# A change to a kernel

A Trainium2 kernel in raw Bass. Each change is traced through the code before it is run; then its result is given, and at the end why.

## The inputs

From the reference program:

~~~python
kernel_name = 'mk_decoder_postln_d1_seqx_r4_c392f3'
~~~

The reference program's inputs, by name, type and shape:

~~~text
x: float32 [2, 512, 1024]
ctx_4096: float32 [2, 1024, 1024]
L0_attn_Wq: float32 [1024, 1024]
L0_attn_Wk: float32 [1024, 1024]
L0_attn_Wv: float32 [1024, 1024]
L0_attn_Wo: float32 [1024, 1024]
L0_xattn_x1_scale: float32 [1]
L0_xattn_x1_zp: float32 [1]
L0_xattn_x2_scale: float32 [1]
L0_xattn_x2_zp: float32 [1]
L0_ffn_g_codes: int32 [2752, 1024]
L0_ffn_g_absmax: float32 [2752, 16]
L0_ffn_g_lora_a: float32 [1024, 16]
L0_ffn_g_lora_b: float32 [16, 2752]
L0_ffn_u_codes: int32 [2752, 1024]
L0_ffn_u_absmax: float32 [2752, 16]
L0_ffn_u_lora_a: float32 [1024, 16]
L0_ffn_u_lora_b: float32 [16, 2752]
L0_ffn_d_codes: int32 [1024, 2752]
L0_ffn_d_absmax: float32 [1024, 43]
L0_ffn_d_lora_a: float32 [2752, 16]
L0_ffn_d_lora_b: float32 [16, 1024]
~~~

## The kernel

This version passes the check below. Parts that the changes do not touch are left out, as marked.

~~~python
from contextlib import ExitStack
import numpy as np
import concourse.bass as bass
from concourse import mybir
ALU = mybir.AluOpType
ACT = mybir.ActivationFunctionType
AX_X = mybir.AxisListType.X
F32 = mybir.dt.float32
F32R = mybir.dt.float32r
BF16 = mybir.dt.bfloat16
I32 = mybir.dt.int32
I16 = mybir.dt.int16
P = 128
BANK = 512
B, S, D = 2, 512, 1024
TOK = B * S
TT = TOK // P
# ... lines 18 to 21 left out
PAIRS = HEADS // 2
DFF = 2752
FT = -(-DFF // P)
FP = FT // 2
# ... lines 26 to 39 left out
def weight_split_slots(ctx, nc, name):
    raw = ctx.enter_context(nc.sbuf_tensor(f"{name}_raw", [P, SLOTS, BANK], F32))
    hi = ctx.enter_context(nc.sbuf_tensor(f"{name}_hi", [P, SLOTS, BANK], F32R))
    lo = ctx.enter_context(nc.sbuf_tensor(f"{name}_lo", [P, SLOTS, BANK], F32R))
# ... lines 44 to 48 left out
def qkv_phase(nc, act_hi, act_lo, qkv, xT, w_qkv):
    NPASS = 3 * D // BANK
    with ExitStack() as ctx:
        x_raw = ctx.enter_context(nc.sbuf_tensor("x_raw", [P, 2, TOK], F32))
        w_raw, w_hi, w_lo = weight_split_slots(ctx, nc, "w_qkv")
        acc = ctx.enter_context(nc.psum_tensor("qkv_acc", [P, TT, BANK], F32))
# ... lines 55 to 88 left out
        def _(act):
# ... lines 90 to 94 left out
            def turn(n, last):
# ... lines 96 to 100 left out
                for t in range(0, TT, 2):
                    act.wait_ge(acc_done, n * TT + (t + 1))
                    nc.scalar.activation(qkv[:, t, bass.ds(n * BANK, BANK)], acc[:, t, :], ACT.Copy
# ... lines 104 to 108 left out
        def _(dve):
# ... lines 110 to 116 left out
            def turn(n, last):
# ... lines 118 to 122 left out
                for t in range(1, TT, 2):
                    dve.wait_ge(acc_done, n * TT + (t + 1))
                    nc.vector.tensor_copy(qkv[:, t, bass.ds(n * BANK, BANK)], acc[:, t, :]).then_inc(odd_out, 1)
# ... lines 126 to 151 left out
def attention_phase(nc, act_hi, act_lo, qkv, ident, ident_r, mask_r, rope):
    UB = 2 + 8 * (PAIRS - 1) + 6
    CR = 2
    with ExitStack() as ctx:
        sb = lambda n, s, d=F32: ctx.enter_context(nc.sbuf_tensor(n, s, d))
# ... lines 157 to 172 left out
        score = ps("score", [P, 2, 2, BANK])
        turned = ps("turned", [P, 2, BANK])
# ... lines 175 to 195 left out
        LAST = PAIRS - 1
# ... lines 197 to 200 left out
        def tile_units(b, hp, i):
# ... lines 202 to 204 left out
            return first + ((2 if is_tile(hp, LAST) else 4) + 2 * (i - 2)), [(0,), (1,)]
# ... lines 206 to 214 left out
        def batches(eng, prologue, body):
            with eng.Fori(0, B) as b:
                prologue(b)
                with eng.Fori(0, LAST) as hp:
                    body(b, hp, hp + 1)
                body(b, LAST, None)
# ... lines 221 to 250 left out
        def _(pe):
# ... lines 252 to 273 left out
            def turn_probs(b, hp, i):
                pe.wait_ge(diag_done, step(b, hp, i) + 1 + CR)
                first, units = tile_units(b, hp, i)
                for k, heads in enumerate(units):
                    bank_free(first + k)
                    bank = tile_bank(i, k, heads)
                    for x, h in enumerate(heads):
# ... lines 281 to 321 left out
        def _(act):
# ... lines 323 to 340 left out
            def probs_hi(b, hp, i):
                first, units = tile_units(b, hp, i)
                for k, heads in enumerate(units):
# ... lines 344 to 386 left out
        def _(dve):
# ... lines 388 to 400 left out
                g = step(b, hp, i)
                dve.wait_ge(exp_done, g + 1 + CR)
                nc.vector.reciprocal(inv_sum[:, i % 2], row_sum[:, i]).then_inc(inv_done, 1)
                dve.wait_ge(inv_done, g + 1 + CR)
                nc.vector.tensor_tensor(diag[:, i % 2], ident[:].unsqueeze(1).broadcast_to([P, 2, P]),
                                        inv_sum[:, i % 2].unsqueeze(2).broadcast_to([P, 2, P]), ALU.mult
                                        ).then_inc(diag_done, 1)
            def probs_lo(b, hp, i):
                first, units = tile_units(b, hp, i)
                for k, heads in enumerate(units):
                    dve.wait_ge(unit_hi, first + (k + 1) + CR)
                    part = lambda pt: pt[:, i % 2, 0:i + 1, heads[0]:heads[-1] + 1]
                    nc.vector.tensor_tensor(part(pt_lo), tile_bank(i, k, heads), part(pt_hi).bitcast(F32),
                                            ALU.subtract).then_inc(unit_lo, 1)
            def v_lo_part(b, hp):
                dve.wait_ge(v_hi_done, b * PAIRS + hp + 1 + CR)
                nc.vector.tensor_tensor(v_lo[:], raw(2, b, hp), v_hi[:].bitcast(F32), ALU.subtract
                                        ).then_inc(v_lo_done, 1)
            def out_lo(b, hp):
                dve.wait_ge(out_hi_done, b * PAIRS + hp + 1 + CR)
                for h in range(2):
                    r = slice(h * HD, (h + 1) * HD)
                    part = lambda a: a[r, bass.ds(hp, 1), bass.ds(b * S, S)].rearrange("p a (t q) -> p a t q", t=ST)
                    last = nc.vector.tensor_tensor(part(act_lo), out_ps[r, :, h:h + 1].rearrange("p t a q -> p a t q"),
                                                   part(act_hi).bitcast(F32), ALU.subtract)
                last.then_inc(out_lo_done, 1)
            def prologue(b):
                qk_lo_part(b, 0, 0)
                qk_lo_part(b, 0, 1)
                maxima(b, 0, 0)
                maxima(b, 0, 1)
                diagonal(b, 0, 0)
                v_lo_part(b, 0)
                diagonal(b, 0, 1)
                probs_lo(b, 0, 0)
                maxima(b, 0, 2)
            def body(b, hp, after):
                probs_lo(b, hp, 1)
                diagonal(b, hp, 2)
                maxima(b, hp, 3)
                if after is not None:
                    qk_lo_part(b, after, 0)
                    qk_lo_part(b, after, 1)
                diagonal(b, hp, 3)
                probs_lo(b, hp, 2)
                if after is not None:
                    maxima(b, after, 0)
                probs_lo(b, hp, 3)
                if after is not None:
                    diagonal(b, after, 0)
                    maxima(b, after, 1)
                    diagonal(b, after, 1)
                    probs_lo(b, after, 0)
                    maxima(b, after, 2)
                out_lo(b, hp)
                if after is not None:
                    v_lo_part(b, after)
            batches(dve, prologue, body)
class Chain:
    def __init__(self, eng, sem):
        self.eng, self.sem, self.count = eng, sem, 0
    def __call__(self, ins):
# ... lines 463 to 472 stand in the diff
    v.chain(last)
def inverse_root(nc, v, mv, rstd, var_ready, root_done, tiles, nth):
    var, root, inv, tmp = (rstd[:, i, tiles.start:tiles.stop] for i in (1, 2, 0, 3))
    nc.vector.tensor_scalar(var, mv[:, tiles.start:tiles.stop, 1], EPS, None, ALU.add).then_inc(var_ready, 1)
    v.eng.wait_ge(root_done, nth)
    v.chain(nc.vector.reciprocal(inv, root))
    v.chain(nc.vector.tensor_tensor(tmp, inv, inv, ALU.mult))
    v.chain(nc.vector.tensor_tensor(tmp, tmp, var, ALU.mult))
    v.chain(nc.vector.tensor_scalar(tmp, tmp, -0.5, 1.5, ALU.mult, ALU.add))
    v.chain(nc.vector.tensor_tensor(inv, inv, tmp, ALU.mult))
GROUPS = [range(0, TT // 2), range(TT // 2, TT)]
def root_on_scalar(nc, act, rstd, var_ready, root_done, tiles, nth):
    act.wait_ge(var_ready, nth)
    c = slice(tiles.start, tiles.stop)
    nc.scalar.activation(rstd[:, 2, c], rstd[:, 1, c], ACT.Sqrt).then_inc(root_done, 1)
class Vec:
    def __init__(self, eng, sem):
        self.eng, self.chain = eng, Chain(eng, sem)
def norm_tensors(ctx, nc, name):
    sb = lambda n, s: ctx.enter_context(nc.sbuf_tensor(f"{name}_{n}", s, F32))
    sem = lambda n: ctx.enter_context(nc.semaphore(f"{name}_{n}"))
    return (sb("stats", [P, TT, 2, 6]), sb("mv", [P, TT, 2]), sb("rstd", [P, 4, TT]),
            sem("chain"), sem("var_ready"), sem("root_done"))
def normalize(nc, out, x, mv, rstd, t):
    return nc.vector.tensor_scalar(out, x, mv[:, t, 0:1], rstd[:, 0, t:t + 1], ALU.subtract, ALU.mult)
def output_phase(nc, act_hi, act_lo, x1, ctx_q, x, w_o, ctx_dram, scales, qc):
    NPASS = D // BANK
    NC = B * KT
    with ExitStack() as ctx:
        w_raw = ctx.enter_context(nc.sbuf_tensor("w_o_raw", [P, SLOTS, BANK], F32))
        w_hi = ctx.enter_context(nc.sbuf_tensor("w_o_hi", [P, KT, BANK], F32R))
        w_lo = ctx.enter_context(nc.sbuf_tensor("w_o_lo", [P, KT, BANK], F32R))
        ctx_raw = ctx.enter_context(nc.sbuf_tensor("ctx_raw", [P, 2, NSRC], F32))
        acc = ctx.enter_context(nc.psum_tensor("o_acc", [P, TT, BANK], F32))
        stats, mv, rstd, chain, var_ready, root_done = norm_tensors(ctx, nc, "ln1")
        sem = lambda n: ctx.enter_context(nc.semaphore(n))
        x_landed = sem("o_x_landed")
        scales_landed = sem("scales_landed")
        ctx_landed = [sem(f"ctx_landed{i}") for i in range(2)]
        ctx_done = sem("ctx_done")
        w_landed = [sem(f"o_w_landed{i}") for i in range(SLOTS)]
        w_hi_done = sem("o_w_hi_done")
        w_lo_done = sem("o_w_lo_done")
        w_used = sem("o_w_used")
        acc_done = sem("o_acc_done")
        acc_out = sem("o_acc_out")
        block = ctx.enter_context(nc.Block())
        units = NPASS * KT
        @block.sync
        def _(sp):
            for u in range(units):
                if u >= SLOTS:
                    sp.wait_ge(w_lo_done, u - SLOTS + 1)
                sp.dma_start(w_raw[:, u % SLOTS, :], w_o[u]).then_inc(w_landed[u % SLOTS], 16)
                if u >= SLOTS - 1:
                    for i in range(u - SLOTS + 1, u - SLOTS + 2 if u < units - 1 else NC):
                        if i >= 2:
                            sp.wait_ge(ctx_done, i - 1)
                        sp.dma_start(ctx_raw[:, i % 2], ctx_dram[i]).then_inc(ctx_landed[i % 2], 16)
        @block.gpsimd
        def _(pool):
            for i, s in enumerate(scales):
                pool.dma_start(qc[:, i:i + 1], s.rearrange("(a n) -> a n", a=1).broadcast_to([P, 1])
                               ).then_inc(scales_landed, 16)
            pool.dma_start(x1[:], x.rearrange("(t p) n -> p t n", p=P)).then_inc(x_landed, 16)
        @block.scalar
        def _(act):
            for u in range(units):
                act.wait_ge(w_landed[u % SLOTS], 16 * (u // SLOTS + 1))
                if u >= KT:
                    act.wait_ge(w_used, u - KT + 1)
                nc.scalar.activation(w_hi[:, u % KT, :], w_raw[:, u % SLOTS, :], ACT.Copy).then_inc(w_hi_done, 1)
            for g, tiles in enumerate(GROUPS):
                root_on_scalar(nc, act, rstd, var_ready, root_done, tiles, g + 1)
        @block.vector
        def _(dve):
            v = Vec(dve, chain)
            dve.wait_ge(scales_landed, 64)
            v.chain(nc.vector.reciprocal(qc[:, 4:6], qc[:, 0:4:2]))
            v.chain(nc.vector.tensor_scalar(qc[:, 6:8], qc[:, 1:4:2], -1.0, QMID, ALU.mult, ALU.add))
            v.chain(nc.vector.tensor_tensor(qc[:, 8:9], qc[:, 0:1], qc[:, 2:3], ALU.mult))
            def split(u):
                dve.wait_ge(w_hi_done, u + 1)
                nc.vector.tensor_tensor(w_lo[:, u % KT, :], w_raw[:, u % SLOTS, :],
                                        w_hi[:, u % KT, :].bitcast(F32), ALU.subtract).then_inc(w_lo_done, 1)
            def quantize(i):
                dve.wait_ge(ctx_landed[i % 2], 16 * (i // 2 + 1))
                t = ctx_raw[:, i % 2]
                v.chain(nc.vector.tensor_scalar(t, t, qc[:, 5:6], qc[:, 3:4], ALU.mult, ALU.add))
                v.chain(nc.vector.tensor_scalar(t, t, 0.0, 255.0, ALU.max, ALU.min))
                nc.vector.tensor_scalar(ctx_q[:, i], t, ROUND, ROUND + QMID, ALU.add, ALU.subtract
                                        ).then_inc(ctx_done, 1)
            def add_acc(n, t):
                dve.wait_ge(acc_done, n * TT + t + 1)
                o = x1[:, t, n * BANK:(n + 1) * BANK]
                nc.vector.tensor_tensor(o, o, acc[:, t, :], ALU.add).then_inc(acc_out, 1)
            for u in range(KT):
                split(u)
                if u >= SLOTS:
                    quantize(u - SLOTS)
            dve.wait_ge(x_landed, 16)
            for t in range(TT):
                add_acc(0, t)
            for u in range(KT, units):
                split(u)
                quantize(u - SLOTS)
            for i in range(units - SLOTS, NC):
                quantize(i)
# ... lines 581 to 588 stand in the diff
            v.chain(last)
        @block.tensor
        def _(pe):
            def product(n, kt, t):
                rows = slice(t * P, (t + 1) * P)
                return three_products(nc, acc[:, t, :], act_hi[:, kt, rows], act_lo[:, kt, rows],
                                      w_hi[:, kt, :], w_lo[:, kt, :], kt == 0, kt == KT - 1)
            for kt in range(KT):
                pe.wait_ge(w_lo_done, kt + 1)
                for t in range(TT):
                    last = product(0, kt, t)
                    if kt == KT - 1:
                        last.then_inc(acc_done, 1)
                if kt == KT - 1:
                    pe.wait_ge(acc_done, TT)
                    pe.sem_inc(w_used, 1)
                else:
                    last.then_inc(w_used, 1)
            for kt in range(KT):
                pe.wait_ge(w_lo_done, KT + kt + 1)
                for t in GROUPS[0]:
                    if kt == 0:
                        pe.wait_ge(acc_out, t + 1)
                    last = product(1, kt, t)
                    if kt == KT - 1:
                        last.then_inc(acc_done, 1)
            for t in GROUPS[1]:
                pe.wait_ge(acc_out, t + 1)
                for kt in range(KT):
                    last = product(1, kt, t)
                last.then_inc(acc_done, 1)
def cross_phase(nc, x1, ctx_q, qc, ident, ident_b):
    with ExitStack() as ctx:
        sb = lambda n, s, d=F32: ctx.enter_context(nc.sbuf_tensor(n, s, d))
        sem = lambda n: ctx.enter_context(nc.semaphore(n))
        tmp = sb("q_tmp", [P, 2, D])
        xq = sb("xq", [P, 2, D])
        q1 = sb("q1", [P, 2, D], BF16)
        q1T = sb("q1T", [P, KT, TOK], BF16)
        ones = sb("q_ones", [P, P], BF16)
        col_term = sb("col_term", [P, B, D])
        row_sum = sb("q_row_sum", [P, TT])
        row_term = sb("row_term", [P, TT])
        mid_sum = sb("mid_sum", [P, 1])
        stats, mv, rstd, chain, var_ready, root_done = norm_tensors(ctx, nc, "ln2")
        acc = ctx.enter_context(nc.psum_tensor("x_acc", [P, 2, D], F32))
        turned = ctx.enter_context(nc.psum_tensor("q_turned", [P, 2, KT, P], BF16))
        scaled = sem("q_scaled")
        clamped = sem("q_clamped")
        ones_set = sem("ones_set")
        col_done = sem("col_done")
        col_out = sem("col_out")
        q_done = sem("q_done")
        q_turned = sem("q_turned_done")
        q_copied = sem("q_copied")
        acc_done = sem("x_acc_done")
        acc_out = sem("x_acc_out")
        block = ctx.enter_context(nc.Block())
        def product(pe, t):
            pe.wait_ge(q_copied, t + 1)
            pe.wait_ge(col_out, 2)
            if t >= 2:
                pe.wait_ge(acc_out, t - 1)
            b = t // ST
            for n in range(2):
                for kt in range(KT):
                    last = nc.tensor.matmul(acc[:, t % 2, n * BANK:(n + 1) * BANK], q1T[:, kt, t * P:(t + 1) * P],
                                            ctx_q[:, b * KT + kt, n * BANK:(n + 1) * BANK],
                                            start=kt == 0, stop=kt == KT - 1)
            last.then_inc(acc_done, 1)
        @block.gpsimd
        def _(pool):
            nc.gpsimd.memset(ones[:], 1.0).then_inc(ones_set, 1)
        @block.tensor
        def _(pe):
            pe.wait_ge(ones_set, 1)
            for b in range(B):
                for n in range(2):
                    for kt in range(KT):
                        last = nc.tensor.matmul(acc[:, b, n * BANK:(n + 1) * BANK], ones[:],
                                                ctx_q[:, b * KT + kt, n * BANK:(n + 1) * BANK],
                                                start=kt == 0, stop=kt == KT - 1)
                last.then_inc(col_done, 1)
            for t in range(TT):
                pe.wait_ge(q_done, t + 1)
                if t >= 2:
                    pe.wait_ge(q_copied, t - 1)
                for kt in range(KT):
                    last = nc.tensor.transpose(turned[:, t % 2, kt], q1[:, t % 2, kt * P:(kt + 1) * P], ident_b[:])
                last.then_inc(q_turned, 1)
                if t:
                    product(pe, t - 1)
            product(pe, TT - 1)
        @block.scalar
        def _(act):
            def scale_x(t):
                if t >= 2:
                    act.wait_ge(q_done, t - 1)
                nc.scalar.activation(xq[:, t % 2], x1[:, t], ACT.Identity, scale=qc[:, 4:5]).then_inc(scaled, 1)
            def shift(t):
                act.wait_ge(clamped, t + 1)
                if t >= 2:
                    act.wait_ge(q_turned, t - 1)
                nc.scalar.activation(q1[:, t % 2], xq[:, t % 2], ACT.Copy, bias=-(ROUND + QMID),
                                     accum_out=row_sum[:, t:t + 1]).then_inc(q_done, 1)
            scale_x(0)
            scale_x(1)
            shift(0)
# ... lines 697 to 708 stand in the diff
            for b in range(B):
                dve.wait_ge(col_done, b + 1)
                nc.vector.tensor_scalar(col_term[:, b], acc[:, b], qc[:, 6:7], None, ALU.mult).then_inc(col_out, 1)
            v.chain(nc.vector.tensor_scalar(mid_sum[:], qc[:, 6:7], float(D), None, ALU.mult))
            def quantize(t):
                s = t % 2
                dve.wait_ge(scaled, t + 1)
                v.chain(nc.vector.tensor_scalar(xq[:, s], xq[:, s], qc[:, 1:2], ROUND, ALU.add, ALU.add))
                nc.vector.tensor_scalar(xq[:, s], xq[:, s], ROUND, ROUND + 255.0, ALU.max, ALU.min
                                        ).then_inc(clamped, 1)
            def finish(t):
                dve.wait_ge(q_done, t + 1)
                v.chain(nc.vector.tensor_scalar(row_term[:, t:t + 1], row_sum[:, t:t + 1], mid_sum[:, 0:1],
                                                qc[:, 7:8], ALU.add, ALU.mult))
                dve.wait_ge(acc_done, t + 1)
                y = tmp[:, t % 2]
                nc.vector.scalar_tensor_tensor(out=y, in0=acc[:, t % 2], scalar=row_term[:, t:t + 1],
                                               in1=col_term[:, t // ST], op0=ALU.add, op1=ALU.add
                                               ).then_inc(acc_out, 1)
# ... lines 728 to 736 stand in the diff
                return last
            dve.wait_ge(col_out, 2)
            quantize(0)
# ... lines 740 to 750 stand in the diff
    ST2 = 2 * NL
    C = 2
    LAST = FP - 1
    with ExitStack() as ctx:
        sb = lambda n, s, d=F32: ctx.enter_context(nc.sbuf_tensor(n, s, d))
        ps = lambda n, s: ctx.enter_context(nc.psum_tensor(n, s, F32))
        sem = lambda n: ctx.enter_context(nc.semaphore(n))
        code = sb("code", [P, 2, W], I32)
        neg = sb("neg", [P, 2, W], I16)
        pos = sb("pos", [P, 2, W], I16)
        term = sb("term", [P, 2, 2, W])
        value = sb("value", [P, 2, W])
        weight = sb("weight", [P, 2, W])
        gu_hi = sb("gu_hi", [P, 4, KT, P], F32R)
        gu_lo = sb("gu_lo", [P, 4, KT, P], F32R)
        d_w = sb("d_w", [P, 2, D])
        h = sb("h", [P, 2, TOK])
        b_raw = sb("b_raw", [R6, 2, 2 * P])
        b_split = sb("b_split", [R6, 2, 2 * P], F32R)
        ad_now = sb("ad_now", [P, 2, 2 * R])
        zero = sb("ffn_zero", [P, TT * 2 * R])
        lora_t = sb("lora_t", [R6, TOK], F32R)
        a_raw = sb("a_raw", [P, KT, R2])
        a_split = sb("a_split", [P, KT, 2 * R2], F32R)
        g_ps = ps("g_ps", [P, TOK])
        u_ps = ps("u_ps", [P, TOK])
        y_ps = ps("y_ps", [P, 2, BANK])
        td_ps = ps("td_ps", [P, TT, R2])
        stats, mv, rstd, ln_chain, var_ready, root_done = norm_tensors(ctx, nc, "ln3")
        turned = [t[:].rearrange("p (k n) -> p k n", k=KT) for t in (g_ps, u_ps)]
        t_ps = y_ps[0:2 * R2].rearrange("p a n -> p (a n)")
        t_low, t_sum = h[0:R2, 0], h[0:R2, 1]
        td_rows = term[:, 1, 0, 0:TT * R2].rearrange("p (t r) -> p t r", t=TT)
        td_turned = u_ps[0:R2]
        td = lora_t
        bd_raw = term[0:R6, 0, 0]
        bd_split = gu_hi[0:R6, 0].rearrange("p k n -> p (k n)")
        last_banks = [y_ps[:, 0], y_ps[:, 1], g_ps[:, 0:BANK], g_ps[:, BANK:2 * BANK]]
        td_done = sem("td_done")
        td_rows_done = sem("td_rows_done")
        td_turned_done = sem("td_turned_done")
        td_hi_done = sem("td_hi_done")
        td_lo_done = sem("td_lo_done")
        bd_landed = sem("bd_landed")
        bd_hi_done = sem("bd_hi_done")
        bd_lo_done = sem("bd_lo_done")
        out_ready = sem("out_ready")
        stored = sem("stored")
        a_landed = sem("a_landed")
        a_hi_done = sem("a_hi_done")
        a_lo_done = sem("a_lo_done")
        turned_done = sem("x_turned_done")
        x_hi_done = sem("x_hi_copied")
        x_lo_done = sem("x_lo_copied")
        t_done = sem("t_done")
        t_low_done = sem("t_low_done")
        t_sum_done = sem("t_sum_done")
        t_hi_done = sem("t_hi_done")
        t_lo_done = sem("t_lo_done")
        code_landed = [sem(f"code_landed{i}") for i in range(2)]
        scale_landed = [sem(f"scale_landed{i}") for i in range(2)]
        b_landed = [sem(f"b_landed{i}") for i in range(2)]
# ... lines 813 to 828 left out
        y_done = sem("y_done")
        y_added = sem("y_added")
# ... lines 831 to 836 left out
        def _(sp):
            for s in (g_done, u_done, relu_done, h_done, y_done, y_added, d_used):
                sp.sem_inc(s, C)
# ... lines 840 to 864 left out
            with sp.Fori(1, LAST) as p:
                turn(p, range(3))
            turn(LAST, range(2))
# ... lines 868 to 874 left out
        def _(pool):
            nc.gpsimd.memset(zero[:], 0.0).then_inc(zero_set, 1)
            with pool.Fori(0, FP) as p:
                for e in range(2):
                    pool.wait_ge(u_done, p * 2 + e - 1 + C)
# ... lines 880 to 890 left out
                pool.wait_ge(d_used, p + C)
# ... lines 892 to 894 left out
        def _(act):
# ... lines 896 to 908 left out
            def make_terms(p, d, turn=False):
                duo = p * 3 + d
                for j, (first, scale) in enumerate(LADDER):
# ... lines 912 to 924 left out
            def split_hi(p, k):
                wait(act, w_ready, p * 6 + (k + 1))
                wait(act, u_done if k % 2 else g_done, p * 2 + (k // 2 - 1 + C))
                nc.scalar.activation(gu_hi[:, k].rearrange("p k n -> p (k n)"), weight[:, k % 2], ACT.Copy
                                     ).then_inc(w_hi_done, 1)
            def relu(p, e):
                wait(act, g_done, p * 2 + (e + 1 + C))
                wait(act, d_used, p + C)
# ... lines 933 to 960 left out
            with act.Fori(0, LAST) as p:
# ... lines 962 to 966 left out
            act.wait_ge(g_done, FP * 2 - 1 + C)
            nc.scalar.activation(bd_split, bd_raw, ACT.Copy).then_inc(bd_hi_done, 1)
            relu(LAST, 1)
# ... lines 970 to 975 left out
            for g, tiles in enumerate(GROUPS):
                root_on_scalar(nc, act, rstd, var_ready, root_done, tiles, g + 1)
        @block.vector
        def _(dve):
# ... lines 980 to 990 left out
            def add_y(p, i):
                wait(dve, y_done, p * (2 * TT) + (i + 1 + C))
                o = y[:, i // 2, (i % 2) * BANK:(i % 2 + 1) * BANK]
                nc.vector.tensor_tensor(o, o, y_ps[:, i % 2], ALU.add).then_inc(y_added, 1)
            def chain(p, d, turn=False, y_of=None, y_after=None):
                duo = p * 3 + d
                def after_operation(n):
                    if y_of is not None and 0 <= n - y_after < 2 * TT:
                        add_y(y_of, n - y_after)
                for j, (first, _) in enumerate(LADDER):
                    for a in range(2):
                        wait(dve, term_ready, duo * ST2 + (2 * j + a + 1))
                        if j == 0:
                            wait(dve, w_ready, duo * 2)
                            nc.vector.tensor_scalar(value[:, a], term[:, a, 0], NF4[first + 1], NF4[0],
                                                    ALU.min, ALU.max).then_inc(step_done, 1)
                        else:
                            wait(dve, step_done, duo * ST2 + (2 * (j - 1) + a + 1))
                            nc.vector.scalar_tensor_tensor(out=value[:, a], in0=term[:, a, j % 2],
                                                           scalar=NF4[first + 1], in1=value[:, a],
                                                           op0=ALU.min, op1=ALU.max).then_inc(step_done, 1)
                        after_operation(2 * j + a)
                    if turn:
                        turned_lo(j)
                for a in range(2):
                    wait(dve, scale_landed[a], 32 * (duo + 1))
                    wait(dve, step_done, duo * ST2 + (ST2 - 1 + a))
                    if d == 2:
                        wait(dve, d_used, p + C)
                    nc.vector.tensor_tensor(d_w[:, a] if d == 2 else weight[:, a], weight[:, a], value[:, a], ALU.mult
                                            ).then_inc(w_ready, 1)
                    after_operation(ST2 + a)
            def split_lo(p, k):
                wait(dve, w_hi_done, p * 4 + (k + 1))
                flat = lambda t: t[:, k].rearrange("p k n -> p (k n)")
                nc.vector.tensor_tensor(flat(gu_lo), weight[:, k % 2], flat(gu_hi).bitcast(F32), ALU.subtract
                                        ).then_inc(w_lo_done, 1)
            def make_h(p, e):
                wait(dve, relu_done, p * 2 + (e + 1 + C))
                wait(dve, u_done, p * 2 + (e + 1 + C))
                nc.vector.tensor_tensor(h[:, e], h[:, e], u_ps[:], ALU.mult).then_inc(h_done, 1)
            Y_FIRST = 9
            Y_NEXT = ST2 + 2 + 2 - Y_FIRST
            fix_pos(0, 0)
            dve.wait_ge(a_hi_done, 1)
            nc.vector.tensor_tensor(a_split[:, :, R2:2 * R2], a_raw[:], a_split[:, :, 0:R2].bitcast(F32),
                                    ALU.subtract).then_inc(a_lo_done, 1)
            chain(0, 0, turn=True)
            turned_lo(TT - 1)
            fix_pos(0, 1)
            split_lo(0, 0)
            split_lo(0, 1)
            dve.wait_ge(t_low_done, 1)
            nc.vector.tensor_tensor(t_sum, t_ps[0:R2, :], t_low, ALU.add).then_inc(t_sum_done, 1)
            dve.wait_ge(t_hi_done, 2)
            nc.vector.tensor_tensor(lora_t[2 * R2:3 * R2, :], t_sum, lora_t[0:R2, :].bitcast(F32), ALU.subtract
                                    ).then_inc(t_lo_done, 1)
            chain(0, 1)
            fix_pos(0, 2)
            split_lo(0, 2)
            split_lo(0, 3)
            chain(0, 2)
            with dve.Fori(0, LAST) as p:
                make_h(p, 0)
                fix_pos(p + 1, 0)
                chain(p + 1, 0)
                fix_pos(p + 1, 1)
                split_lo(p + 1, 0)
                split_lo(p + 1, 1)
                make_h(p, 1)
                chain(p + 1, 1, y_of=p, y_after=Y_FIRST)
                fix_pos(p + 1, 2)
                for k in (2, 3):
                    split_lo(p + 1, k)
                    add_y(p, Y_NEXT - 4 + k)
                chain(p + 1, 2, y_of=p, y_after=-Y_NEXT)
            make_h(LAST, 0)
            dve.wait_ge(bd_hi_done, 1)
            low = slice(R2, 2 * R2)
            nc.vector.tensor_tensor(bd_split[low], bd_raw[low], bd_split[low].bitcast(F32), ALU.subtract
                                    ).then_inc(bd_lo_done, 1)
            make_h(LAST, 1)
            dve.wait_ge(td_hi_done, 2)
            nc.vector.tensor_tensor(td[2 * R2:3 * R2, :], td_turned, td[0:R2, :].bitcast(F32), ALU.subtract
                                    ).then_inc(td_lo_done, 1)
            v = Vec(dve, ln_chain)
            for g, tiles in enumerate(GROUPS):
                for i in range(2 * tiles.start, 2 * tiles.stop):
# ... lines 1079 to 1086 stand in the diff
        @block.tensor
        def _(pe):
            halves = [slice(n * BANK, (n + 1) * BANK) for n in range(2)]
            td_flat = td_ps[:].rearrange("p t r -> p (t r)")
            for t in range(TT):
                if t >= 2:
                    pe.wait_ge(x_lo_done, t - 1)
                for kt in range(KT):
                    last = nc.tensor.transpose(turned[t % 2][:, kt], y[:, t, kt * P:(kt + 1) * P], ident[:])
                last.then_inc(turned_done, 1)
            pe.wait_ge(x_lo_done, TT)
            pe.wait_ge(a_lo_done, 1)
            for c in halves:
                for kt in range(KT):
                    both = dict(out=t_ps[:, c], lhsT=a_split[:, kt], rhs=act_hi[:, kt, c])
                    if kt == 0:
                        nc.tensor.matmul(**both, start=True, stop=False)
                    nc.tensor.matmul(t_ps[0:R2, c], a_split[:, kt, 0:R2], act_lo[:, kt, c], start=False,
                                     stop=False, skip_group_check=True)
                    if kt:
                        last = nc.tensor.matmul(**both, start=False, stop=kt == KT - 1)
            last.then_inc(t_done, 1)
            pe.wait_ge(zero_set, 1)
            nc.tensor.matmul(td_flat, zero[:, 0:P], zero[:], start=True, stop=False)
            def up(p, e, g):
                k = 2 * e + (0 if g else 1)
                wait(pe, w_lo_done, p * 4 + (k + 1))
                wait(pe, relu_done if g else h_done, p * 2 + (e + C))
                out = g_ps if g else u_ps
                for c in halves:
                    for kt in range(KT):
                        three_products(nc, out[:, c], gu_hi[:, k, kt], gu_lo[:, k, kt],
                                       act_hi[:, kt, c], act_lo[:, kt, c], kt == 0, False)
                    if g:
                        wait(pe, b_ready, p * 2 + (e + 1))
                        if isinstance(p, int) and p == 0:
                            pe.wait_ge(t_lo_done, 1)
                    cols = slice(0, P) if g else slice(P, 2 * P)
                    last = nc.tensor.matmul(out[:, c], b_split[:, e, cols], lora_t[:, c], start=False, stop=True)
                last.then_inc(g_done if g else u_done, 1)
            def down(p):
                wait(pe, h_done, p * 2 + (2 + C))
                wait(pe, ad_ready, p * 16 + 16)
                wait(pe, w_ready, p * 6 + 6)
                for i in range(2 * TT):
                    wait(pe, y_added, p * (2 * TT) + (i - 1 + C))
                    t, n = slice(i // 2 * P, (i // 2 + 1) * P), halves[i % 2]
                    for e in range(2):
                        if i % 2:
                            nc.tensor.matmul(td_ps[:, i // 2], h[:, e, t], ad_now[:, e], start=False, stop=False,
                                             skip_group_check=True)
                        last = nc.tensor.matmul(y_ps[:, i % 2], h[:, e, t], d_w[:, e, n], start=e == 0, stop=e == 1)
                    last.then_inc(y_done, 1)
                wait(pe, y_done, p * (2 * TT) + (2 * TT + C))
                pe.sem_inc(d_used, 1)
            up(0, 0, True)
            with pe.Fori(0, LAST) as p:
                up(p, 0, False)
                up(p, 1, True)
                up(p, 1, False)
                up(p + 1, 0, True)
                down(p)
            up(LAST, 0, False)
            up(LAST, 1, True)
            up(LAST, 1, False)
            wait(pe, h_done, FP * 2 + C)
            wait(pe, ad_ready, FP * 16)
            for t in range(TT):
                for e in range(2):
                    nc.tensor.matmul(td_ps[:, t], h[:, e, t * P:(t + 1) * P], ad_now[:, e], start=False, stop=False,
                                     skip_group_check=True)
            nc.tensor.matmul(td_flat, zero[:, 0:P], zero[:], start=False, stop=True).then_inc(td_done, 1)
            wait(pe, w_ready, FP * 6)
            def last_down(i):
                wait(pe, y_added, LAST * (2 * TT) + (max(i - 3, 0) + C))
                for e in range(2):
                    nc.tensor.matmul(last_banks[i % 4], h[:, e, i // 2 * P:(i // 2 + 1) * P], d_w[:, e, halves[i % 2]],
                                     start=e == 0, stop=False)
            last_down(0)
            pe.wait_ge(td_rows_done, 1)
# ... lines 1167 to 1181 stand in the diff
        def _(pool):
            nc.gpsimd.memset(ident[:], 0.0).then_inc(step, 1)
            nc.gpsimd.memset(mask[:], 0.0).then_inc(step, 1)
            pool.wait_ge(step, 2)
            nc.gpsimd.affine_select(out=ident[:], in_=ident[:], compare_op=ALU.not_equal, fill=1.0, base=0,
                                    pattern=[[-1, P]], channel_multiplier=1).then_inc(step, 1)
            nc.gpsimd.affine_select(out=mask[:], in_=mask[:], compare_op=ALU.is_ge, fill=MASKED, base=0,
                                    pattern=[[-1, P]], channel_multiplier=1).then_inc(step, 1)
            pool.wait_ge(step, 4)
            nc.gpsimd.tensor_copy(ident_b[:], ident[:])
            nc.gpsimd.tensor_copy(ident_r[:], ident[:])
            nc.gpsimd.tensor_copy(mask_r[:], mask[:])
def program(nc, xT, x, w_qkv, w_o, ctx_dram, rope, s1, z1, s2, z2, codes, scales, gu_lora_a, gu_lora_b, d_lora_a,
            d_lora_b, out):
    with ExitStack() as ctx:
        sb = lambda n, s, d=F32: ctx.enter_context(nc.sbuf_tensor(n, s, d))
        act_hi = sb("act_hi", [P, KT, TOK], F32R)
        act_lo = sb("act_lo", [P, KT, TOK], F32R)
        ident = sb("ident", [P, P])
        ident_b = sb("ident_b", [P, P], BF16)
        with nc.sbuf_tensor("ident_r", [P, P], F32R) as ident_r, nc.sbuf_tensor("mask_r", [P, P], F32R) as mask_r:
            constants_phase(nc, ident, ident_b, ident_r, mask_r)
            with nc.sbuf_tensor("qkv", [P, TT, 3 * D], F32) as qkv:
                qkv_phase(nc, act_hi, act_lo, qkv, xT, w_qkv)
                attention_phase(nc, act_hi, act_lo, qkv, ident, ident_r, mask_r, rope)
        x1 = sb("x1", [P, TT, D])
        with nc.sbuf_tensor("ctx_q", [P, B * KT, NSRC], BF16) as ctx_q, nc.sbuf_tensor("qc", [P, 16], F32) as qc:
            output_phase(nc, act_hi, act_lo, x1, ctx_q, x, w_o, ctx_dram, (s1, z1, s2, z2), qc)
            cross_phase(nc, x1, ctx_q, qc, ident, ident_b)
        ffn_phase(nc, act_hi, act_lo, x1, ident, codes, scales, gu_lora_a, gu_lora_b, d_lora_a, d_lora_b, out)
def rope_table():
    inv = (1.0 / 10000.0 ** (np.arange(0, HD, 2, dtype=np.float32) / HD)).astype(np.float32)
    ang = np.arange(S, dtype=np.float32)[:, None] * inv[None]
    cs = np.stack([np.cos(ang), np.sin(ang)]).astype(np.float32)
    cs = np.repeat(cs, 2, axis=2)
    return cs.reshape(2, ST, P, HD).transpose(2, 0, 1, 3)
def kernel(**inputs):
    import concourse.bacc as _bacc
    from concourse.bass_utils import run_bass_kernel_spmd as _run
    g = {k: np.asarray(v) for k, v in inputs.items()}
    f = {k[7:]: v for k, v in g.items() if k.startswith("L0_ffn_")}
    pad = FT * P - DFF
    x = g["x"].reshape(TOK, D)
    def tiles(w):
        return w.reshape(KT, P, -1, BANK).transpose(2, 0, 1, 3).reshape(-1, P, BANK)
    def up_codes(c):
        c = np.pad(c, ((0, pad), (0, 0))).reshape(FT, P, KT, P)
        return c.transpose(0, 3, 2, 1).reshape(FT, P, D)
    def up_scales(a):
        a = np.pad(a, ((0, pad), (0, 0))).reshape(FT, P, KT, 2)
        return a.transpose(3, 0, 2, 1).reshape(2, FT, D)
    def pairs(gu_d):
        gt, ut, dt = (a.reshape(FP, 2, *a.shape[1:]) for a in gu_d)
        return np.stack([gt[:, 0], ut[:, 0], gt[:, 1], ut[:, 1], dt[:, 0], dt[:, 1]], axis=1).reshape(6 * FP, *gt.shape[2:])
    codes = pairs([up_codes(f["g_codes"]), up_codes(f["u_codes"]),
                   np.pad(f["d_codes"], ((0, 0), (0, pad))).reshape(D, FT, P).transpose(1, 2, 0)])
    d_scales = np.pad(f["d_absmax"], ((0, 0), (0, pad // QB))).reshape(D, FT, 2).transpose(2, 1, 0)
    gs, us = up_scales(f["g_absmax"]), up_scales(f["u_absmax"])
    scales = np.stack([pairs([gs[b], us[b], d_scales[b]]) for b in range(2)])
    zeros = np.zeros((R, FT * P), np.float32)
    gb, ub = (np.pad(f[k], ((0, 0), (0, pad))) for k in ("g_lora_b", "u_lora_b"))
    gu_b = np.stack([np.concatenate([gb, zeros] * 3), np.concatenate([zeros, ub] * 3)])
    gu_b = gu_b.reshape(2, 6 * R, FT, P).transpose(2, 1, 0, 3).reshape(FT, 6 * R, 2 * P)
    arrays = {
        "in_xT": x.T.reshape(KT, P, TOK),
        "in_x": x,
        "in_w_qkv": np.concatenate([tiles(g["L0_attn_W" + c]) for c in "qkv"]),
        "in_w_o": tiles(g["L0_attn_Wo"]),
# ... lines 1250 to 1267 left out
~~~

## The check

Each version is built for the chip and then run in the instruction-level simulator with its race detector on. The run must end, and the outputs must be finite and agree with the reference within bounds. A version can fail by a data race, a semaphore race, a deadlock, NaN or inf, wrong values, a read of memory that it has not written, or a refusal by the build. The simulator fills memory that was never written with NaN and refuses most reads of bytes that still belong to an earlier tile.

## Change 1, to the kernel above

~~~diff
--- before.py
+++ after.py
@@ -463,10 +463,9 @@
         ins.then_inc(self.sem, 1)
         self.count += 1
         self.eng.wait_ge(self.sem, self.count)
-def row_stats(nc, v, x, stats, mv, tiles):
-    for t in tiles:
-        for h in range(2):
-            last = nc.vector.bn_stats(stats[:, t, h], x[:, t, h * BANK:(h + 1) * BANK])
+def half_stats(nc, x, stats, t, h):
+    return nc.vector.bn_stats(stats[:, t, h], x[:, t, h * BANK:(h + 1) * BANK])
+def row_stats(nc, v, last, stats, mv, tiles):
     v.chain(last)
     for t in tiles:
         last = nc.vector.bn_aggr(mv[:, t], stats[:, t])
@@ -581,8 +580,10 @@
             for g, tiles in enumerate(GROUPS):
                 for t in tiles:
                     add_acc(1, t)
-                dve.wait_ge(acc_out, TT + tiles.stop)
-                row_stats(nc, v, x1, stats, mv, tiles)
+                    half_stats(nc, x1, stats, t, 0)
+                    dve.wait_ge(acc_out, TT + t + 1)
+                    last = half_stats(nc, x1, stats, t, 1)
+                row_stats(nc, v, last, stats, mv, tiles)
                 inverse_root(nc, v, mv, rstd, var_ready, root_done, tiles, g + 1)
                 for t in tiles:
                     last = normalize(nc, x1[:, t], x1[:, t], mv, rstd, t)
@@ -697,12 +698,13 @@
             for t in range(TT):
                 if t + 2 < TT:
                     scale_x(t + 2)
+                if t == TT // 2 + 1:
+                    root_on_scalar(nc, act, rstd, var_ready, root_done, GROUPS[0], 1)
                 if t + 1 < TT:
                     shift(t + 1)
                 act.wait_ge(q_turned, t + 1)
                 nc.scalar.activation(q1T[:, :, t * P:(t + 1) * P], turned[:, t % 2], ACT.Copy).then_inc(q_copied, 1)
-            for g, tiles in enumerate(GROUPS):
-                root_on_scalar(nc, act, rstd, var_ready, root_done, tiles, g + 1)
+            root_on_scalar(nc, act, rstd, var_ready, root_done, GROUPS[1], 2)
         @block.vector
         def _(dve):
             v = Vec(dve, chain)
@@ -728,9 +730,12 @@
                 dve.wait_ge(acc_out, t + 1)
                 v.chain(nc.vector.scalar_tensor_tensor(out=x1[:, t], in0=y, scalar=qc[:, 8:9], in1=x1[:, t],
                                                        op0=ALU.mult, op1=ALU.add))
-            def norm(g):
+                for h in range(2):
+                    last = half_stats(nc, x1, stats, t, h)
+                return last
+            def norm(g, last):
                 tiles = GROUPS[g]
-                row_stats(nc, v, x1, stats, mv, tiles)
+                row_stats(nc, v, last, stats, mv, tiles)
                 inverse_root(nc, v, mv, rstd, var_ready, root_done, tiles, g + 1)
                 for t in tiles:
                     last = normalize(nc, x1[:, t], x1[:, t], mv, rstd, t)
@@ -740,11 +745,11 @@
             for t in range(1, TT):
                 quantize(t)
                 if t >= 2:
-                    finish(t - 2)
+                    last = finish(t - 2)
+                    if t - 2 == GROUPS[0][-1]:
+                        norm(0, last)
             finish(TT - 2)
-            norm(0)
-            finish(TT - 1)
-            v.chain(norm(1))
+            v.chain(norm(1, finish(TT - 1)))
 def ffn_phase(nc, act_hi, act_lo, y, ident, codes, scales, lora_a, lora_b, d_lora_a, d_lora_b, out):
     R2, R6 = 2 * R, 6 * R
     W = D
@@ -1079,8 +1084,12 @@
                     dve.wait_ge(y_done, LAST * (2 * TT) + (i + 1 + C))
                     o = y[:, i // 2, (i % 2) * BANK:(i % 2 + 1) * BANK]
                     nc.vector.tensor_tensor(o, o, last_banks[i % 4], ALU.add).then_inc(y_added, 1)
-                dve.wait_ge(y_added, LAST * (2 * TT) + 2 * tiles.stop + C)
-                row_stats(nc, v, y, stats, mv, tiles)
+                    if i % 2:
+                        dve.wait_ge(y_added, LAST * (2 * TT) + i + C)
+                        half_stats(nc, y, stats, i // 2, 0)
+                        dve.wait_ge(y_added, LAST * (2 * TT) + (i + 1) + C)
+                        last = half_stats(nc, y, stats, i // 2, 1)
+                row_stats(nc, v, last, stats, mv, tiles)
                 inverse_root(nc, v, mv, rstd, var_ready, root_done, tiles, g + 1)
                 for t in tiles:
                     normalize(nc, y[:, t], y[:, t], mv, rstd, t).then_inc(out_ready, 1)
@@ -1167,15 +1176,15 @@
             for t in range(TT):
                 last = nc.tensor.transpose(td_turned[:, t * P:(t + 1) * P], td_rows[:, t], ident[:])
             last.then_inc(td_turned_done, 1)
-            for i in range(1, 4):
+            for i in range(1, 3):
                 last_down(i)
             pe.wait_ge(bd_lo_done, 1)
             pe.wait_ge(td_lo_done, 1)
             for i in range(2 * TT):
                 nc.tensor.matmul(last_banks[i % 4], td[:, i // 2 * P:(i // 2 + 1) * P], bd_split[:, halves[i % 2]],
                                  start=False, stop=True).then_inc(y_done, 1)
-                if i + 4 < 2 * TT:
-                    last_down(i + 4)
+                if i + 3 < 2 * TT:
+                    last_down(i + 3)
 def constants_phase(nc, ident, ident_b, ident_r, mask_r):
     with nc.semaphore("const_step") as step, nc.sbuf_tensor("mask", [P, P], F32) as mask, nc.Block() as block:
         @block.gpsimd
~~~

### Trace

1. The hunks in order:
- `row_stats` loses its `bn_stats` loop. `half_stats` issues one `bn_stats` into `stats[:, t, h]`, and `row_stats` takes `last`.
- Output phase: statistics are issued per tile after `add_acc(1, t)`, with per-tile waits on `acc_out`.
- Cross phase, scalar queue: the group 0 root moves to trip t = 5 of the loop, between `scale_x(7)` and `shift(6)`.
- Cross phase, `finish`: two `bn_stats` follow the x1 update, and `norm` takes `last`.
- Cross phase, vector loop: `norm(0, last)` runs after `finish(3)`, and `norm(1, ...)` after `finish(7)`.
- FFN vector tail: statistics come after each odd i, with two waits on `y_added`.
- FFN tensor tail: three `last_down` instead of four run ahead over the four banks of `last_banks`.

2. Constants: TOK = 1024, so TT = 8 and GROUPS is 0..3 and 4..7. `stats` is [P, 8, 2, 6], so each `stats[:, t, h]` is its own six columns. No tensor is added.

3. `row_stats`: does `v.chain(last)` cover every `bn_stats` that `bn_aggr` reads? `last` is the latest `bn_stats` of the group. The Trainium skill's PSUM page calls the VectorE queue strict FIFO, and its VectorE page says that the DRAIN after every DVE op does not by itself make a read-after-write safe, so a wait or an explicit drain is needed. The chain increments on `last` and waits for it, and the older `bn_stats` lie in front of it on that FIFO. The group's `bn_aggr` results are then chained by the printed `v.chain(last)`.

4. Output phase, half 0: `half_stats(nc, x1, stats, t, 0)` reads x1[:, t, 0:512] before the new wait. Who wrote it, and is that write complete? `add_acc(0, t)` wrote it and raised `acc_out` to t + 1. Pass 1 on the tensor queue does `pe.wait_ge(acc_out, t + 1)` before its product for t, whose end raises `acc_done` to 8 + t + 1. `add_acc(1, t)` waits for that value. For t = 0 it is `acc_out` 1, then `acc_done` 9; for t = 7, `acc_out` 8, then `acc_done` 16. Half 0 is thus ordered through the tensor engine, and `add_acc(1, t)` writes only columns 512 to 1023.

5. Output phase, half 1: `dve.wait_ge(acc_out, TT + t + 1)`. After `add_acc(1, 0)` the count is 9, the awaited value; after t = 3 it is 12, after t = 7 it is 16. The only writer of `acc_out` is this queue. The tensor waits ask for at most 8 and are unaffected. Group 0 is normalized in place only after its chained aggregates and root, so the statistics reads of those tiles precede the writes. Group 1 touches other tiles.

6. Cross phase, scalar order: scale 0, scale 1, shift 0; then for t = 0 scale 2, shift 1, copy 0; ... t = 4 scale 6, shift 5, copy 4; t = 5 scale 7, root group 0, shift 6, copy 5. Vector order: q0, q1, q2, f0, q3, f1, q4, f2, q5, f3, norm 0, q6, f4, q7, f5, f6, f7, norm 1. Can the root and norm 0 wait on each other in a ring?

7. The root waits for `var_ready` 1, given by norm 0 after f3. f3 wants `q_done` 4 (shift 3, scalar trip 2) and `acc_done` 4, product 3. Product 3 follows the transposes of tile 4, which want `q_done` 5 (shift 4, trip 3) and `q_copied` 3 (copy 2). Product 3 wants `q_copied` 4 (copy 3, trip 3) and `acc_out` 2 (f1). q5 wants `scaled` 6 (scale 5, trip 3). All of these precede trip 5 on the scalar queue.

8. The scalar queue must also reach the root. shift 5 in trip 4 wants `clamped` 6, given by q5, which precedes f3. copy 4 wants `q_turned` 5, given above. scale 7 wants `q_done` 6, given by shift 5. The root then raises `root_done` to 1 and norm 0 continues. shift 6 wants `clamped` 7 from q6, which follows norm 0; q6 wants `scaled` 7, present since trip 4. No ring: the root stands before shift 6 and norm 0 before q6, so the order agrees on both queues. At the tail, f7 wants product 7, which needs copy 7, placed ahead of the group 1 root.

9. Does norm 0 overwrite x1 tiles that another engine still reads? Scalar `scale_x` reads x1[:, 0..3]; q5 already waited for `scaled` 6, so scale 0 to 5 are complete. f0 to f3 chained their x1 updates, and f4 to f7 use tiles 4 to 7. The `bn_stats` in `finish` follow a chained x1 update, so they read finished data. `rstd` and `mv` columns are separate per group. The final normalize of norm 0 is not chained, but later chains on the same FIFO and the last `v.chain(norm(1, ...))` follow it, and no instruction between reads x1[:, 0..3].

10. `last` for norm 0 is the return of `finish(3)`: `GROUPS[0][-1]` is 3, reached at t = 5. For norm 1 it is `finish(7)`; f4 to f6 statistics precede it. The dropped return of `finish(TT - 2)` loses no wait.

11. FFN vector tail: `y_added` starts at C = 2 by `sem_inc`, and each of LAST passes adds 16. After add i it stands at LAST*16 + i + 1 + C. For i = 1, the first wait is LAST*16 + 1 + C, which is add 0, the write of half 0 of tile 0; the second is one more, add 1, half 1. For i = 7 the values are 7 + C and 8 + C for tile 3; for i = 15, 15 + C and 16 + C. Both suit the bytes read. The removed wait, 2*`tiles.stop` + C, equals the last of these per group.

12. FFN tensor tail: does a bank get restarted before it is read? `last_down(j)` waits for `max(j - 3, 0) + C`, so j = 4 wants add 0, the previous user of bank 0. Issued now are 0, 1, 2; then matmul 0, `last_down(3)`; matmul 1, `last_down(4)` wanting add 0; matmul 12, `last_down(15)` wanting add 11. Matmul i always finds its bank opened: index i was opened before the loop for i below 3, otherwise in trip i - 3. All 16 are opened once.

13. Could that tail stall? Trip i waits for add i - 1, whose matmul was issued in the prior trip. At i = 8 it wants add 7, which the vector engine issues before group 0's normalization. Bank 3 is opened later than before, and its old contents in g_ps were consumed no later. A start clears only its own 2 KiB bank, per the Trainium skill's PSUM page, so the other open groups keep their bits.

14. Weighing: no fault was found. The riskiest new access is the mid-loop group 0 root, which could have locked scalar and vector queues; it closes because `norm(0, last)` stands before `quantize(6)` and `root_on_scalar` before `shift(6)`, with every need of `finish(3)` met by trip 4. The half 0 read in the output phase closes on `pe.wait_ge(acc_out, t + 1)`. The forecast is a pass.

Verdict before the run: it passes the check (chance of passing: 93 in 100).

### Result

The version passed the check.

## Why change 1 passed

A near version failed with a data race:

~~~text
RaceCondition: Single-core race (core 0)
READ(x1) without proper synchronization with prior op WRITE(x1) which is DVE instruction #1560, but this READ is only synchronized with DVE instructions through #1559.
Prior Instruction I-4370 : DVE TensorTensor wait:S[y_done]>=163 out=[dt.float32@x1_set:[[8192, 128], [1, 512]]] in=[dt.float32@x1_set:[[8192, 128], [1, 512]], dt.float32@y_ps_set:[[1024, 128], [1, 512]]] op=AluOpType.add  update:S[y_added]++1
Current Instruction I-4373 : DVE BNStats out=[dt.float32@ln3_stats_set:[[96, 128], [1, 6]]] in=[dt.float32@x1_set:[[8192, 128], [1, 512]]] 
~~~

From that version to this one:

~~~diff
--- before.py
+++ after.py
@@ -1086,4 +1086,5 @@
                     nc.vector.tensor_tensor(o, o, last_banks[i % 4], ALU.add).then_inc(y_added, 1)
                     if i % 2:
+                        dve.wait_ge(y_added, LAST * (2 * TT) + i + C)
                         half_stats(nc, y, stats, i // 2, 0)
                         dve.wait_ge(y_added, LAST * (2 * TT) + (i + 1) + C)
~~~

The easiest place to break is the FFN tail, where `half_stats(nc, y, stats, i // 2, 0)` reads a half that the vector queue wrote in add i - 1, with only add i between. The line that holds it is `dve.wait_ge(y_added, LAST * (2 * TT) + i + C)`. FT = 22, FP = 11 and LAST = 10, so at i = 1 it waits for 160 + 1 + 2 = 163, exactly add 0.

The near version lacks only that line. Its message names the pair: I-4370 waits `S[y_done]>=163`, which is 160 + 0 + 1 + 2, so it is add 0; I-4373 is the BNStats reading the same 512 columns. Nothing else covers it: the add for i = 1 waits for matmul 1, and the tensor queue before that has passed only `last_down(3)`, whose `y_added` wait is 162. For odd i from 3 to 13, matmul i follows `last_down(i + 2)`, which reaches add i - 2, one short of add i - 1; matmul 15 has only `last_down(15)` before it, which reaches add 11.

The rule is from the message, and the Trainium skill's VectorE page agrees: same-engine order does not make a read-after-write safe. The output phase needs no such line, since `pe.wait_ge(acc_out, t + 1)` precedes the product that `add_acc(1, t)` awaits. The kernel before the change waited for the whole group with `2 * tiles.stop + C`.

On a chip. No chip run of this version is shown, and a pass in the simulator leaves that open.

The trace in hindsight. Step 11 decided it: it matched the first wait, LAST*16 + 1 + C, to add 0, the write of half 0. Step 11 did not ask what would remain without that wait; the near run shows that the next add's `y_done` wait orders nothing there. Step 14 left this read out of its riskiest accesses, although step 4 had found why the similar read in the output phase needs no new wait. The pass settles, in the simulator, step 12's bank reuse and step 13's stall question.

To carry over. When statistics are moved in between in-place adds on VectorE, check each read for a wait that reaches its own writer's count, or an explicit drain; a wait on the next add's input counts only if the producer of that input had waited, directly or through another engine's wait, for the earlier add.
